# A change to a kernel

A Trainium2 kernel in Tile for eight cores. Each change is traced through the code before it is run; then its result is given, and at the end why.

## The inputs

From the reference program:

~~~python
kernel_name = 'mk_adaln_d1_jaxref_r8_9707ab'
~~~

The reference program's inputs, by name, type and shape, before any split over the cores:

~~~text
L0_attn_x: bfloat16 [4, 512, 256]
L0_attn_Wq_down: bfloat16 [256, 48]
L0_attn_q_norm_w: bfloat16 [48]
L0_attn_Wq_up: bfloat16 [48, 2048]
L0_attn_Wq_rope: bfloat16 [256, 1024]
L0_attn_Wkv_down: bfloat16 [256, 64]
L0_attn_kv_norm_w: bfloat16 [64]
L0_attn_Wk_up: bfloat16 [64, 2048]
L0_attn_Wv_up: bfloat16 [64, 2048]
L0_attn_Wk_rope: bfloat16 [256, 1024]
L0_attn_Wout: bfloat16 [2048, 256]
L0_ffn_gate_w: bfloat16 [16, 256]
L0_ffn_W1: bfloat16 [16, 176, 256]
L0_ffn_W2: bfloat16 [16, 256, 176]
L0_ffn_W3: bfloat16 [16, 176, 256]
L0_ffn_Ws1: bfloat16 [352, 256]
L0_ffn_Ws2: bfloat16 [256, 352]
L0_ffn_Ws3: bfloat16 [352, 256]
L0_c: bfloat16 [4, 256]
L0_wmod: bfloat16 [256, 1536]
~~~

## The kernel

This version passes the check below. Parts that the changes do not touch are left out, as marked.

~~~python
import numpy as np
import concourse.bass as bass
from concourse import mybir
from concourse.libnrt import (
    TRN2_NUM_CORES_PER_NODE,
    PhysicalAddress,
    get_dma_mask_from_physical,
    logical_to_physical_core_id,
)
F = mybir.ActivationFunctionType
A = mybir.AluOpType
X = mybir.AxisListType.X
f32, bf, f16 = mybir.dt.float32, mybir.dt.bfloat16, mybir.dt.float16
ALL = ("core_a", "core_b", "hbm")
SCALE = 192.0 ** -0.5
RC_MIN, RC_MAX = 1e-30, 1e28
def input_shard_spec():
    return {
        "L0_attn_x": (("core_a", "core_b"), "hbm", None),
        "L0_c": (("core_a", "core_b"), None),
        "L0_attn_Wq_up": (None, ALL),
        "L0_attn_Wk_up": (None, ALL),
# ... lines 23 to 31 left out
def _rope_table():
# ... lines 33 to 38 left out
    cos, sin = np.tile(cos, (2, 1)), np.tile(sin, (2, 1))
# ... lines 40 to 44 left out
def kernel(tc, ins, outs):
    nc = tc.nc
    I = {k[3:]: v for k, v in ins.items()}
# ... lines 48 to 51 left out
    ) as ps, tc.tile_pool(
        name="dr", bufs=1, space=bass.MemoryType.DRAM
    ) as dr:
        def S(shape, dt, name):
            return sb.tile(shape, dt, name=name)
        def W(shape, dt, name, bufs=3):
            return wk.tile(shape, dt, name=name, tag=name, bufs=bufs)
        def P(shape, tag, bufs, dt=f32):
            return ps.tile(shape, dt, name="p_" + tag, tag=tag, bufs=bufs)
        def rpow(dst, src, e, pool=False):
            if not pool:
                nc.scalar.activation(dst, src, F.Ln, bias=eps[:, e : e + 1])
                nc.scalar.activation(dst, dst, F.Exp, scale=-0.5)
                return
            e = (1e-5, 1e-6)[e - 1]
            nc.vector.tensor_scalar(out=dst, in0=src, scalar1=e, scalar2=None, op0=A.add)
            nc.gpsimd.tensor_tensor(out=dst, in0=dst, in1=nhalf[:, 0 : dst.shape[1]], op=A.pow)
        def view(n):
            return I[n].rearrange("(k p) m -> p k m", p=128)
# ... lines 71 to 93 left out
        def unit(dst, perm=False):
            nc.gpsimd.affine_select(
                out=dst,
                in_=dst,
                compare_op=A.not_equal,
                fill=1.0,
                base=-1 if perm else 0,
                pattern=[[-2, 64], [1, 2]] if perm else [[-1, 128]],
                channel_multiplier=1,
            )
# ... lines 104 to 117 left out
        L = {}
# ... lines 119 to 139 left out
        KO = S([128, 16, 256], f16, "KO")
        KP = S([128, 16, 256], f16, "KP")
        VO = S([128, 2, 65], f16, "VO")
        VP = S([128, 2, 65], f16, "VP")
# ... lines 144 to 152 left out
        yo = [S([128, 256], bf, f"yo{t}") for t in range(2)]
        y_all = [S([128, 8, 256], bf, f"y_all{t}") for t in range(2)]
        nhalf = S([128, 4], f32, "nhalf")
        nc.gpsimd.memset(nhalf[:], -0.5)
        ones = S([128, 1], f32, "ones")
        nc.gpsimd.memset(ones[:], 1.0)
        eps = S([128, 3], f32, "eps")
        for i, v in enumerate((0.0, 1e-5, 1e-6)):
# ... lines 161 to 165 left out
        CE = [S([128, 3, 8, 128], f16, f"CE{t}") for t in range(2)]
        unit(idb[:])
        unit(idh[:, 0, :])
        unit(idh[:, 1, :], perm=True)
        with tc.collective(
            replica_groups=[list(range(8))],
            shared_outs=[fl_all[:], y_redo[0][:], y_redo[1][:], pm_all[:], pv_all[:], KP[:], VP[:], wt_all[:], w2_all[:], w2l_all[:], y_all[0][:], y_all[1][:]],
            sems=15,
        ) as cc:
            sem = list(cc.sems)
            def sigmoid(dst, src, shape, by_silu):
                nz = W(shape, f32, "nz")
                if by_silu:
                    sm_ = W(shape, f32, "zs")
                    nc.vector.tensor_scalar(out=nz[:], in0=src, scalar1=-80.0, scalar2=None, op0=A.max)
                    nc.vector.tensor_tensor(out=sm_[:], in0=nz[:], in1=nz[:], op=A.mult)
                    nc.vector.tensor_scalar(
                        out=sm_[:], in0=sm_[:], scalar1=1e-12, scalar2=2e-6, op0=A.is_lt, op1=A.mult
                    )
                    nc.vector.tensor_tensor(out=nz[:], in0=nz[:], in1=sm_[:], op=A.add)
                    nc.scalar.activation(sm_[:], nz[:], F.Silu)
                    nc.vector.reciprocal(nz[:], nz[:])
                    yield
                    nc.vector.tensor_tensor(out=dst, in0=sm_[:], in1=nz[:], op=A.mult)
                    return
                nc.vector.tensor_scalar(out=nz[:], in0=src, scalar1=-1.0, scalar2=80.0, op0=A.mult, op1=A.min)
                nc.scalar.activation(nz[:], nz[:], F.Exp)
                yield
                nc.vector.tensor_scalar(out=nz[:], in0=nz[:], scalar1=1.0, scalar2=None, op0=A.add)
                nc.vector.reciprocal(dst, nz[:])
            sc = S([128, 2], f16, "sc")
            modc = S([128, 8], f32, "modc")
            def modulation(col, blks):
# ... lines 199 to 210 left out
                nc.vector.tensor_scalar(
                    out=modc[:, col + 2 : col + 4], in0=pm[:, 2:4], scalar1=1.0, scalar2=None, op0=A.add
                )
            def modulate(eng, dst, pt, mod0, dt):
                s_, b_ = modc[:, mod0 + 2 + dt : mod0 + 3 + dt], modc[:, mod0 + dt : mod0 + dt + 1]
                if eng is nc.scalar:
                    nc.scalar.activation(dst, pt, F.Identity, bias=b_, scale=s_)
                else:
                    nc.vector.tensor_scalar(out=dst, in0=pt, scalar1=s_, scalar2=b_, op0=A.mult, op1=A.add)
            KOv = KO[:].rearrange("p (a b) t -> p a b t", b=2)
            cosb = tab[:, 0, :].unsqueeze(1).to_broadcast([128, 2, 256])
            sinb = tab[:, 1, :].unsqueeze(1).to_broadcast([128, 2, 256])
            def rope_raw(n, j):
                xr = P([128, 2, 256], "r", 2)
                for c in range(2):
                    m0 = (2 * j + c) * 128
                    for k in range(2):
                        nc.tensor.matmul(
                            xr[:, c, :], lhsT=wr[n][:, k, m0 : m0 + 128], rhs=hT[:, k, :], start=(k == 0), stop=(k == 1)
                        )
                return xr
            def rope_terms(xr):
                t1 = W([128, 2, 256], f16, "t1")
                t2 = W([128, 2, 256], f16, "t2")
                nc.vector.tensor_tensor(out=t1[:], in0=xr[:], in1=cosb, op=A.mult)
                nc.vector.tensor_tensor(out=t2[:], in0=xr[:], in1=sinb, op=A.mult)
                return t1, t2
            def key_rope(j, t1, t2):
                z = P([128, 2, 256], "s", 2)
                zf = z[:].rearrange("p c t -> p (c t)")
                nc.tensor.matmul(zf, lhsT=idh[:, 0, :], rhs=t1[:].rearrange("p c t -> p (c t)"), start=True, stop=False)
                nc.tensor.matmul(zf, lhsT=idh[:, 1, :], rhs=t2[:].rearrange("p c t -> p (c t)"), start=False, stop=True)
                js = slice(2 * j, 2 * j + 2)
                nc.scalar.copy(KOv[0:64, js, 0, :], z[0:64])
                nc.scalar.copy(KOv[64:128, js, 1, :], z[64:128])
            E_ = mybir.EngineType
            with tc.manual_schedule(engines={E_.PE, E_.Activation, E_.DVE}):
                wps = P([128, 512], "s", 2)
                for _ in range(9):
                    nc.tensor.matmul(wps[:], lhsT=warm[:, 0:128], rhs=warm[:], start=True, stop=True)
                st = S([128, 2, 6], f32, "st")
                mv = S([128, 2, 2], f32, "mv")
# ... lines 253 to 257 left out
                nc.vector.bn_aggr(mv[:, 1, :], st[:, 1, :])
                nc.vector.tensor_scalar(out=nz[:], in0=cT[:], scalar1=-1.0, scalar2=80.0, op0=A.mult, op1=A.min)
                rpow(rs[:], mv[:, :, 1], 1)
                nc.scalar.activation(nz[:], nz[:], F.Exp)
                xhs = []
                for t in range(2):
                    xh = W([128, 256], f32, "xh", 2)
                    nc.vector.tensor_scalar(
                        out=xh[:], in0=x[:, t, :], scalar1=mv[:, t, 0:1], scalar2=rs[:, t : t + 1],
                        op0=A.subtract, op1=A.mult,
                    )
                    xhs.append(xh)
                nc.vector.tensor_scalar(out=nz[:], in0=nz[:], scalar1=1.0, scalar2=None, op0=A.add)
                nc.vector.reciprocal(nz[:], nz[:])
                nc.vector.tensor_tensor(out=sc[:], in0=nz[:], in1=cT[:], op=A.mult)
                hT = S([128, 2, 256], f16, "hT")
                pts = [P([128, 256], "r", 2) for dt in range(2)]
# ... lines 275 to 280 left out
                for dt in range(2):
                    modulate(nc.scalar if dt else nc.vector, hT[:, dt, :], pts[dt][:], 0, dt)
                pd = P([128, 2, 112], "t", 1)
                for t in range(2):
# ... lines 285 to 360 left out
                for j in range(4):
                    js = slice(2 * j, 2 * j + 2)
                    nc.gpsimd.tensor_copy(KOv[64:128, js, 0, :], ckvT[64:128, :].unsqueeze(1).to_broadcast([64, 2, 256]))
                    nc.gpsimd.tensor_copy(KOv[0:64, js, 1, :], ckvT[0:64, :].unsqueeze(1).to_broadcast([64, 2, 256]))
                inc = cc.remote_dma_broadcast_einops(
                    pm_all[:], pm_[:], remote_sem=sem[0], repeat="R p f -> S p R f"
                )
                cc.wait_inc(sem[0], inc, acquire=[pm_all[:]])
                node = TRN2_NUM_CORES_PER_NODE
                phys_of = [logical_to_physical_core_id(lg, 0, trn_type="TRN2") for lg in range(node)]
# ... lines 371 to 373 left out
                for part in ((0, 1, 2), (3, 4)):
                    for arm in tc.SwitchCoreId([mybir.EngineType.Pool], n=node):
# ... lines 376 to 378 left out
                        for q in part:
                            src, dst = pieces[q]
                            cc.remote_dma_fused(
                                [
                                    bass.RemoteDMATransfer(
                                        dma_engine_mask=mask,
                                        srcs=[src],
                                        dsts=[bass.Dst(dst, rid=pa.rid, pnc=pa.pnc, write_sem=sem[1 + q].sem)],
                                        alu_op=bass.HOSTGEN_ALU_COPY,
                                    )
                                ]
                            )
                for q, (src, dst) in enumerate(pieces):
                    cc.wait_inc(sem[1 + q], 16, acquire=[dst])
                inc = cc.remote_dma_broadcast_einops(
                    pv_all[:], pv[:], remote_sem=sem[11], repeat="R p f -> S p R f"
                )
                cc.wait_inc(sem[11], inc, acquire=[pv_all[:]])
                def prepare13(i):
                    n = "13"[i]
                    pt = P([128, 2, 396], "to"[i], 1, bf)
                    for dt in range(2):
                        for t in range(4):
                            m = 128 if t < 3 else 12
                            nc.tensor.transpose(
                                pt[:, dt, t * 128 : t * 128 + m], L[n][0:m, t, dt * 128 : dt * 128 + 128], idb[0:m, 0:m]
                            )
                    nc.scalar.copy(wt[:, i, :, :], pt[:])
                    if i:
                        inc = cc.remote_dma_broadcast_einops(
                            wt_all[:], wt[:].rearrange("p a k f -> p (a k f)"), remote_sem=sem[6],
                            repeat="R p f -> S p R f",
                        )
                        cc.wait_inc(sem[6], inc, acquire=[wt_all[:]])
                def prepare2():
                    pt = P([128, 3, 256], "t", 1, bf)
                    ptl = P([12, 256], "o", 1, bf)
                    for dt in range(2):
                        for t in range(3):
                            nc.tensor.transpose(
                                pt[:, t, dt * 128 : dt * 128 + 128], L2[:, dt, t * 128 : t * 128 + 128], idb[:]
                            )
                        nc.tensor.transpose(ptl[:, dt * 128 : dt * 128 + 128], L2[:, dt, 384:396], idb[:])
                    nc.vector.tensor_copy(w2[:], pt[:])
                    nc.vector.tensor_copy(w2l[:], ptl[:])
                    inc = cc.remote_dma_broadcast_einops(
                        w2_all[:], w2[:].rearrange("p a f -> p (a f)"), remote_sem=sem[7], repeat="R p f -> S p R f"
                    )
                    cc.wait_inc(sem[7], inc, acquire=[w2_all[:]])
                    inc = cc.remote_dma_broadcast_einops(
                        w2l_all[:], w2l[:], remote_sem=sem[8], repeat="R p f -> S (R p) f"
                    )
                    cc.wait_inc(sem[8], inc, acquire=[w2l_all[:]])
                QS = S([128, 16, 256], f16, "QS")
                tq = []
                def query_stack(j):
                    t1, t2 = tq[j]
                    if j == 0:
                        zz = P([128, 2, 2, 256], "s", 2)
                    for c in range(2):
                        pr = 2 * j + c
                        z = zz[:, c] if j == 0 else P([128, 2, 256], "r", 2)[:]
                        mh = pm_all[:, pr, :]
                        nc.tensor.matmul(z[64:128, 0, :], lhsT=mh[:, 0:64], rhs=cqT[:], start=True, stop=True)
                        for b, sl in ((0, slice(0, 64)), (1, slice(64, 128))):
                            nc.tensor.matmul(z[sl, b, :], lhsT=idh[:, 0, sl], rhs=t1[:, c, :], start=True, stop=False)
                            nc.tensor.matmul(z[sl, b, :], lhsT=idh[:, 1, sl], rhs=t2[:, c, :], start=False, stop=True)
                        nc.tensor.matmul(z[0:64, 1, :], lhsT=mh[:, 64:128], rhs=cqT[:], start=True, stop=True)
                        if c:
                            nc.scalar.copy(QS[:, 2 * pr : 2 * pr + 2, :], z)
                        else:
                            nc.vector.tensor_copy(QS[:, 2 * pr : 2 * pr + 2, :], z)
                x1 = [S([128, 256], f32, f"x1{t}") for t in range(2)]
                h2 = [S([128, 2, 128], f16, f"h2{t}") for t in range(2)]
                OT = [S([128, 8, 128], f16, f"OT{t}") for t in range(2)]
                ts_ = [slice(0, 128), slice(128, 256)]
                pes, ons = {}, {}
                rcs = S([128, 8, 4], f32, "rcs")
                def scores(t, pr):
                    sp = P([128, 2, 4, 128], "s", 2)
                    for b in range(2):
                        h = 2 * pr + b
                        for kt in range(4):
                            kk = (KO if kt < 2 else KP)[:, h, ts_[kt % 2]]
                            nc.tensor.matmul(sp[:, b, kt, :], lhsT=kk, rhs=QS[:, h, ts_[t]], start=True, stop=True)
                    pe = W([128, 2, 4, 128], bf, "pe", 6)
                    nc.scalar.activation(pe[:], sp[:], F.Exp, scale=SCALE)
                    pes[t, pr] = pe
                def attend(t, j):
                    po = P([128, 4, 65], "o", 1)
                    for i in range(4):
                        for kt in range(4):
                            vv = (VO if kt < 2 else VP)[:, kt % 2, :]
                            nc.tensor.matmul(
                                po[:, i, :], lhsT=pes[t, 2 * j + i // 2][:, i % 2, kt, :], rhs=vv,
                                start=(kt == 0), stop=(kt == 3),
                            )
                    rc = rcs[:, 4 * t + j, :]
                    nc.vector.tensor_scalar(out=rc, in0=po[:, :, 64], scalar1=1e-37, scalar2=None, op0=A.max)
                    nc.vector.reciprocal(rc, rc)
                    on = W([128, 4, 64], f16, "on")
                    nc.vector.tensor_tensor(
                        out=on[:], in0=po[:, :, 0:64], in1=rc.unsqueeze(2).to_broadcast([128, 4, 64]), op=A.mult
                    )
                    ons[t, j] = on
                def flip(t, j):
                    pt = P([128, 2, 128], "t", 1, f16)
                    onv = ons[t, j][:].rearrange("p (c b) d -> p c (b d)", c=2)
                    for c in range(2):
                        nc.tensor.transpose(pt[:, c, :], onv[:, c, :], idh[:, 0, :])
                    nc.vector.tensor_copy(OT[t][:, 2 * j : 2 * j + 2, :], pt[:])
# ... lines 490 to 492 left out
                gwT = S([128, 2, 16], bf, "gwT")
                def late_modulation():
                    modulation(4, (3, 4))
                    nc.gpsimd.tensor_copy(scb[:], sc[:].unsqueeze(2).to_broadcast([128, 2, 128]))
                    pg = P([128, 2, 256], "r", 2)
                    for i, blk in enumerate((2, 5)):
                        for k in range(2):
                            nc.tensor.matmul(
                                pg[:, i, :], lhsT=scb[:, k, :], rhs=wmod[:, k, blk * 256 : blk * 256 + 256],
                                start=(k == 0), stop=(k == 1),
                            )
                    nc.scalar.copy(gab[:], pg[:])
                    ptg = P([128, 2, 16], "t", 1, bf)
                    for dt in range(2):
                        nc.tensor.transpose(ptg[:, dt, :], gw[:, dt * 128 : dt * 128 + 128], idb[0:16, 0:16])
                    nc.vector.tensor_copy(gwT[:], ptg[:])
                def residual_gate(i):
                    g_, s_ = gab[:, i, :], gsg[:, i, :]
                    nc.vector.tensor_scalar(out=s_, in0=g_, scalar1=0.0, scalar2=2.0, op0=A.is_ge, op1=A.mult)
                    nc.vector.scalar_tensor_tensor(out=g_, in0=s_, scalar=-1.0, in1=g_, op0=A.add, op1=A.mult)
                    nc.vector.tensor_scalar(out=g_, in0=g_, scalar1=0.25, scalar2=None, op0=A.max)
                    nc.vector.scalar_tensor_tensor(out=g_, in0=s_, scalar=-1.0, in1=g_, op0=A.add, op1=A.mult)
                def middle(t):
                    pa_ = P([128, 256], "r", 2)
                    for pr in range(8):
                        nc.tensor.matmul(
                            pa_[:], lhsT=OT[t][:, pr, :], rhs=pv_all[:, pr, :], start=(pr == 0), stop=(pr == 7)
                        )
                    yield
                    nc.vector.tensor_tensor(out=x1[t][:], in0=pa_[:], in1=gab[:, 0, :], op=A.mult)
                    nc.vector.tensor_tensor(out=x1[t][:], in0=x1[t][:], in1=x[:, t, :], op=A.add)
                    st = W([128, 6], f32, "bnst")
                    mv = W([128, 2], f32, "bnmv")
                    nc.vector.bn_stats(st[:], x1[t][:])
                    nc.vector.bn_aggr(mv[:], st[:])
                    rs = W([128, 1], f32, "rstd")
                    rpow(rs[:], mv[:, 1:2], 1, True)
                    yield
                    xh = W([128, 256], f32, "xh", 2)
                    nc.vector.tensor_scalar(
                        out=xh[:], in0=x1[t][:], scalar1=mv[:, 0:1], scalar2=rs[:], op0=A.subtract, op1=A.mult
                    )
                    yield
# ... lines 536 to 539 left out
                    for dt in range(2):
                        modulate(nc.scalar if t and dt else nc.vector, h2[t][:, dt, :], pt[:, dt, :], 4, dt)
                    yield
                    pl = P([128, 16], "t", 1)
# ... lines 544 to 548 left out
                    g8 = W([128, 8], f32, "g8")
                    nc.gpsimd.memset(g8[:], -1.0)
                    nc.vector.tensor_reduce(
                        out=g8[:, 0:4], in_=sg[:].rearrange("p (g e) -> p g e", e=4), axis=X, op=A.max
                    )
                    m8 = W([128, 8], f32, "m8")
                    nc.vector.max(m8[:], g8[:])
                    ms = W([128, 16], f32, "ms")
                    nc.vector.scalar_tensor_tensor(
# ... lines 558 to 560 left out
                        in1=sg[:].rearrange("p (g e) -> p g e", e=4),
                        op0=A.is_ge,
                        op1=A.mult,
                    )
                    n8 = W([128, 8], f32, "n8")
                    cb = W([128, 16], f32, "cb")
                    sm = W([128, 1], f32, "sm")
                    cmb = W([128, 16], f16, "cmb")
                    nc.vector.max(n8[:], ms[:])
                    nc.vector.scalar_tensor_tensor(
                        out=cb[:], in0=ms[:], scalar=n8[:, 3:4], in1=ms[:], op0=A.is_ge, op1=A.mult, accum_out=sm[:]
                    )
                    nc.vector.reciprocal(sm[:], sm[:])
                    nc.vector.tensor_scalar(out=cmb[:], in0=cb[:], scalar1=sm[:], scalar2=None, op0=A.mult)
                    yield
                    ptc = P([16, 128], "t", 1, f16)
# ... lines 577 to 580 left out
                    cd = dr.tile([2, 8, 128], f16, name=f"cd{t}")
                    nc.sync.dma_start(out=cd[:].rearrange("e r q -> r e q"), in_=cmT[:])
                    for i, e, p0, p1 in ((0, 0, 0, 128), (1, 0, 0, 48), (1, 1, 48, 128), (2, 1, 0, 96)):
                        nc.sync.dma_start(
                            out=CE[t][p0:p1, i], in_=cd[e].unsqueeze(0).to_broadcast([p1 - p0, 8, 128])
                        )
                    yield
# ... lines 588 to 590 left out
                def pool_work():
                    for t in range(2):
                        nc.gpsimd.memset(CE[t][96:128, 2], 1.0)
                    for ak in range(4):
                        nc.gpsimd.tensor_copy(
                            wl[:, ak], wt_all[:].rearrange("p r (k f) -> p k r f", k=4)[:, ak, :, 384:396]
                        )
                tiles = [(r, t) for t in range(3) for r in range(8)]
                groups = [tiles[i : i + 4] for i in range(0, 24, 4)] + [[(-1, 3)]]
                py, hps, g1s = {}, {}, {}
                def hidden(t, gi, copy=False):
                    grp = groups[gi]
                    hp = P([128, 2, 4, 128], "s", 2)
                    for a in range(2):
                        for i, (r, ti) in enumerate(grp):
                            for k in range(2):
                                if r >= 0:
                                    lw, m = wv[:, r, a, k, ti * 128 : ti * 128 + 128], 128
                                else:
                                    lw, m = wl[:, 2 * a + k].rearrange("p r f -> p (r f)"), 96
                                nc.tensor.matmul(
                                    hp[0:m, a, i, :], lhsT=lw, rhs=h2[t][:, k, :], start=(k == 0), stop=(k == 1)
                                )
                    u = W([128, 4, 128], f16, "u", 6)
                    n = len(grp)
                    nc.scalar.activation(u[0:m, 0:n, :], hp[0:m, 0, 0:n, :], F.Silu)
                    h3 = hp[0:m, 1, 0:n, :]
                    if copy:
                        hs = W([128, 4, 128], f16, "h3", 6)
                        nc.scalar.copy(hs[0:m, 0:n, :], h3)
                        h3 = hs[0:m, 0:n, :]
                    hps[t, gi] = h3, u, m
                def product(t, gi):
                    h3, u, m = hps[t, gi]
                    n = len(groups[gi])
                    g1 = W([128, 4, 128], f16 if n == 4 else bf, "g1" if n == 4 else "gl", 8 if n == 4 else 2)
                    nc.vector.tensor_tensor(out=g1[0:m, 0:n, :], in0=h3, in1=u[0:m, 0:n, :], op=A.mult)
                    g1s[t, gi] = g1, m
                def combine(t, gi, eng=nc.vector):
                    grp = groups[gi]
                    if (t, gi) not in g1s:
                        product(t, gi)
                    g1, m = g1s[t, gi]
                    if len(grp) == 4:
                        g = W([128, 4, 128], bf, "g")
                        ce = CE[t][:].rearrange("p i r q -> p (i r) q")[:, 4 * gi : 4 * gi + 4, :]
                        eng.tensor_tensor(out=g[:], in0=g1[:], in1=ce, op=A.mult)
                    else:
                        g = g1
                    if t not in py:
                        py[t] = P([128, 256], "ot"[t], 1), [0]
                    y, done = py[t]
                    for i, (r, ti) in enumerate(grp):
                        rw = w2v[:, r, ti, :] if r >= 0 else w2l_all[:]
                        nc.tensor.matmul(y[:], lhsT=g[0:m, i, :], rhs=rw, start=(done[0] == 0), stop=(done[0] == 24))
                        done[0] += 1
                def finish(t, dest, rsem):
                    y = py[t][0]
                    yt = W([128, 256], f32, "yt")
                    nc.vector.tensor_tensor(out=yt[:], in0=y[:], in1=gab[:, 1, :], op=A.mult)
                    nc.vector.tensor_tensor(out=yo[t][:], in0=yt[:], in1=x1[t][:], op=A.add)
                    inc = cc.remote_dma_broadcast_einops(
                        dest[:], yo[t][:], remote_sem=rsem, repeat="R p f -> S p R f"
                    )
                    cc.wait_inc(rsem, inc, acquire=[dest[:]])
                    nc.sync.dma_start(
                        out=out.rearrange("b s d -> (b s) d").rearrange("(r t p) d -> t p r d", r=8, t=2)[t],
                        in_=dest[:],
                    )
                flt = S([1, 8], f32, "flt")
                fli = S([1, 1], mybir.dt.int32, "fli")
                def range_check():
                    lim = W([128, 2], f32, "lim")
                    rv = rcs[:].rearrange("p a b -> p (a b)")
                    nc.vector.tensor_reduce(out=lim[:, 0:1], in_=rv, axis=X, op=A.min)
                    nc.vector.tensor_reduce(out=lim[:, 1:2], in_=rv, axis=X, op=A.max)
                    bad = W([128, 2], f32, "bad")
                    nc.vector.tensor_scalar(out=bad[:, 0:1], in0=lim[:, 0:1], scalar1=RC_MIN, scalar2=None, op0=A.is_lt)
                    nc.vector.tensor_scalar(out=bad[:, 1:2], in0=lim[:, 1:2], scalar1=RC_MAX, scalar2=None, op0=A.is_gt)
                    yield
                    pf = P([1, 2], "t", 1)
                    nc.tensor.matmul(pf[:], lhsT=ones[:], rhs=bad[:], start=True, stop=True)
                    nc.vector.tensor_reduce(out=fl[:], in_=pf[:], axis=X, op=A.add)
                    inc = cc.remote_dma_broadcast_einops(
                        fl_all[:], fl[:], remote_sem=sem[12], repeat="R p f -> S p (R f)"
                    )
                    cc.wait_inc(sem[12], inc, acquire=[fl_all[:]])
                    yield
                    nc.vector.tensor_reduce(out=flt[:, 0:1], in_=fl_all[:], axis=X, op=A.add)
                    nc.vector.tensor_scalar(out=fli[:], in0=flt[:, 0:1], scalar1=1.0, scalar2=None, op0=A.min)
                    yield
                def safe_scores(t, pr):
                    pe = W([128, 2, 4, 128], bf, "pe", 6)
                    for b in range(2):
                        h = 2 * pr + b
                        sp = P([128, 2, 256], "s", 2)
                        for i, kk in enumerate((KO, KP)):
                            nc.tensor.matmul(sp[:, i, :], lhsT=QS[:, h, ts_[t]], rhs=kk[:, h, :], start=True, stop=True)
                        nm = W([128, 1], f32, "nm")
                        nc.vector.tensor_reduce(
                            out=nm[:], in_=sp[:].rearrange("p a k -> p (a k)"), axis=X, op=A.max
                        )
                        nc.vector.tensor_scalar(out=nm[:], in0=nm[:], scalar1=-SCALE, scalar2=None, op0=A.mult)
                        w = W([128, 4, 128], bf, "wsafe")
                        nc.scalar.activation(
                            w[:].rearrange("p a k -> p (a k)"), sp[:].rearrange("p a k -> p (a k)"), F.Exp,
                            scale=SCALE, bias=nm[:],
                        )
                        pt = P([128, 4, 128], "r", 2, bf)
                        for kt in range(4):
                            nc.tensor.transpose(pt[:, kt, :], w[:, kt, :], idb[:])
                        nc.vector.tensor_copy(pe[:, b], pt[:])
                    pes[t, pr] = pe
                tq.append(rope_terms(xq[0]))
                xq.append(rope_raw("q", 1))
                prepare13(0)
                tq.append(rope_terms(xq[1]))
                query_stack(0)
                xq.append(rope_raw("q", 2))
                prepare13(1)
                tq.append(rope_terms(xq[2]))
                scores(0, 0)
                query_stack(1)
                scores(0, 1)
                xq.append(rope_raw("q", 3))
                tq.append(rope_terms(xq[3]))
                scores(0, 2)
                attend(0, 0)
                query_stack(2)
                scores(0, 3)
                flip(0, 0)
                query_stack(3)
                scores(0, 4)
                attend(0, 1)
                scores(0, 5)
                late_modulation()
                flip(0, 1)
                scores(0, 6)
                attend(0, 2)
                prepare2()
                pool_work()
                scores(0, 7)
                flip(0, 2)
                m0, m1, chk = middle(0), middle(1), range_check()
                scores(1, 0)
                attend(0, 3)
                residual_gate(0)
                scores(1, 1)
                flip(0, 3)
                scores(1, 2)
                next(m0)
                attend(1, 0)
                next(m0)
                scores(1, 3)
                flip(1, 0)
                scores(1, 4)
                attend(1, 1)
                next(m0)
                scores(1, 5)
                flip(1, 1)
                next(m0)
                scores(1, 6)
                next(m0)
                attend(1, 2)
                next(m0)
                next(m0)
                scores(1, 7)
                flip(1, 2)
                next(m0)
                hidden(0, 0, True)
                attend(1, 3)
                hidden(0, 1, True)
                next(m0)
                next(m0)
                flip(1, 3)
                next(m1)
                next(m1)
                hidden(0, 2, True)
                hidden(0, 3, True)
                product(0, 0)
                next(m1)
                product(0, 1)
                hidden(0, 4, True)
                next(m1)
                next(m1)
                product(0, 2)
                next(chk)
                product(0, 3)
                hidden(0, 5, True)
                next(m1)
                next(m1)
                product(0, 4)
                hidden(0, 6)
                next(m1)
                product(0, 6)
                product(0, 5)
                hidden(1, 0, True)
                next(chk)
                combine(0, 0)
                combine(0, 1)
                hidden(1, 1, True)
                combine(0, 2)
                next(m1)
                next(m1)
                residual_gate(1)
                product(1, 0)
                hidden(1, 2)
                combine(0, 3)
                product(1, 1)
                combine(0, 4)
                product(1, 2)
                hidden(1, 3)
                combine(0, 5)
                combine(0, 6)
                finish(0, y_all[0], sem[9])
                product(1, 3)
                hidden(1, 4)
                product(1, 4)
                hidden(1, 5)
                next(chk)
                product(1, 5)
                hidden(1, 6)
                product(1, 6)
                combine(1, 0)
                combine(1, 1)
                combine(1, 2)
                combine(1, 3)
                combine(1, 4)
                combine(1, 5)
                combine(1, 6)
                finish(1, y_all[1], sem[10])
            bad = nc.values_load(fli[0:1, 0:1], min_val=0, max_val=1)
            with tc.If(bad > 0):
                py.clear(), hps.clear(), g1s.clear()
                for t in range(2):
                    for j in range(4):
                        for c in range(2):
                            safe_scores(t, 2 * j + c)
                        attend(t, j)
                        flip(t, j)
                    for _ in middle(t):
                        pass
                    for g in range(7):
                        hidden(t, g)
                        combine(t, g)
                    finish(t, y_redo[t], sem[13 + t])
~~~

## The check

Each version is built for the chip and then run in the instruction-level simulator with its race detector on. The run must end, and the outputs must be finite and agree with the reference within bounds. A version can fail by a data race, a semaphore race, a deadlock, NaN or inf, wrong values, a read of memory that it has not written, or a refusal by the build. The simulator fills memory that was never written with NaN and refuses most reads of bytes that still belong to an earlier tile. Tile gives a tile its slot at its first write; tiles of one tag take their slots in the order in which the code first writes them, while other ready work may be reordered; a deadlock over slots is found when the kernel is built. The race detector takes semaphore waits and drains, with what follows from them, as order. Queue order serves between TensorE's matmuls and transposes, except in the row-tile case below; on another engine it does not order a compute instruction's write after an earlier compute instruction's read, whatever the distance. It also counts as data races, when nothing orders them, two engines on one PSUM bank and 32-partition quadrant, reads included; two matmuls from different row tiles of one tiling mode into one bank and quadrant; and two Pool instructions in which different Q7 cores both read or both write the same 16 partitions, the cores being counted from each operand's start partition. A wait on an engine's compute instruction covers its earlier compute instructions. Most reads of SBUF or PSUM bytes last written under another tensor's name are refused, padding included.

## Change 1, to the kernel above

~~~diff
--- before.py
+++ after.py
@@ -220,8 +220,8 @@
             KOv = KO[:].rearrange("p (a b) t -> p a b t", b=2)
             cosb = tab[:, 0, :].unsqueeze(1).to_broadcast([128, 2, 256])
             sinb = tab[:, 1, :].unsqueeze(1).to_broadcast([128, 2, 256])
-            def rope_raw(n, j):
-                xr = P([128, 2, 256], "r", 2)
+            def rope_raw(n, j, tag="r"):
+                xr = P([128, 2, 256], tag, 2 if tag == "r" else 1)
                 for c in range(2):
                     m0 = (2 * j + c) * 128
                     for k in range(2):
@@ -433,6 +433,7 @@
                 tq = []
                 def query_stack(j):
                     t1, t2 = tq[j]
+                    zs = []
                     if j == 0:
                         zz = P([128, 2, 2, 256], "s", 2)
                     for c in range(2):
@@ -444,10 +445,15 @@
                             nc.tensor.matmul(z[sl, b, :], lhsT=idh[:, 0, sl], rhs=t1[:, c, :], start=True, stop=False)
                             nc.tensor.matmul(z[sl, b, :], lhsT=idh[:, 1, sl], rhs=t2[:, c, :], start=False, stop=True)
                         nc.tensor.matmul(z[0:64, 1, :], lhsT=mh[:, 64:128], rhs=cqT[:], start=True, stop=True)
-                        if c:
-                            nc.scalar.copy(QS[:, 2 * pr : 2 * pr + 2, :], z)
-                        else:
-                            nc.vector.tensor_copy(QS[:, 2 * pr : 2 * pr + 2, :], z)
+                        zs.append(z)
+                        if j:
+                            stack_copy(j, c, z)
+                    if not j:
+                        for c in range(2):
+                            stack_copy(j, c, zs[c])
+                def stack_copy(j, c, z):
+                    pr = 2 * j + c
+                    (nc.scalar.copy if c else nc.vector.tensor_copy)(QS[:, 2 * pr : 2 * pr + 2, :], z)
                 x1 = [S([128, 256], f32, f"x1{t}") for t in range(2)]
                 h2 = [S([128, 2, 128], f16, f"h2{t}") for t in range(2)]
                 OT = [S([128, 8, 128], f16, f"OT{t}") for t in range(2)]
@@ -508,10 +514,10 @@
                     nc.vector.tensor_copy(gwT[:], ptg[:])
                 def residual_gate(i):
                     g_, s_ = gab[:, i, :], gsg[:, i, :]
-                    nc.vector.tensor_scalar(out=s_, in0=g_, scalar1=0.0, scalar2=2.0, op0=A.is_ge, op1=A.mult)
-                    nc.vector.scalar_tensor_tensor(out=g_, in0=s_, scalar=-1.0, in1=g_, op0=A.add, op1=A.mult)
-                    nc.vector.tensor_scalar(out=g_, in0=g_, scalar1=0.25, scalar2=None, op0=A.max)
-                    nc.vector.scalar_tensor_tensor(out=g_, in0=s_, scalar=-1.0, in1=g_, op0=A.add, op1=A.mult)
+                    nc.gpsimd.tensor_scalar(out=s_, in0=g_, scalar1=0.0, scalar2=2.0, op0=A.is_ge, op1=A.mult)
+                    nc.gpsimd.scalar_tensor_tensor(out=g_, in0=s_, scalar=-1.0, in1=g_, op0=A.add, op1=A.mult)
+                    nc.gpsimd.tensor_scalar(out=g_, in0=g_, scalar1=0.25, scalar2=None, op0=A.max)
+                    nc.gpsimd.scalar_tensor_tensor(out=g_, in0=s_, scalar=-1.0, in1=g_, op0=A.add, op1=A.mult)
                 def middle(t):
                     pa_ = P([128, 256], "r", 2)
                     for pr in range(8):
@@ -597,7 +603,7 @@
                         )
                 tiles = [(r, t) for t in range(3) for r in range(8)]
                 groups = [tiles[i : i + 4] for i in range(0, 24, 4)] + [[(-1, 3)]]
-                py, hps, g1s = {}, {}, {}
+                py, hps, g1s, gs = {}, {}, {}, {}
                 def hidden(t, gi, copy=False):
                     grp = groups[gi]
                     hp = P([128, 2, 4, 128], "s", 2)
@@ -626,17 +632,11 @@
                     g1 = W([128, 4, 128], f16 if n == 4 else bf, "g1" if n == 4 else "gl", 8 if n == 4 else 2)
                     nc.vector.tensor_tensor(out=g1[0:m, 0:n, :], in0=h3, in1=u[0:m, 0:n, :], op=A.mult)
                     g1s[t, gi] = g1, m
-                def combine(t, gi, eng=nc.vector):
+                def combine(t, gi):
                     grp = groups[gi]
-                    if (t, gi) not in g1s:
-                        product(t, gi)
-                    g1, m = g1s[t, gi]
-                    if len(grp) == 4:
-                        g = W([128, 4, 128], bf, "g")
-                        ce = CE[t][:].rearrange("p i r q -> p (i r) q")[:, 4 * gi : 4 * gi + 4, :]
-                        eng.tensor_tensor(out=g[:], in0=g1[:], in1=ce, op=A.mult)
-                    else:
-                        g = g1
+                    if (t, gi) not in gs:
+                        weigh(t, gi)
+                    g, m = gs[t, gi]
                     if t not in py:
                         py[t] = P([128, 256], "ot"[t], 1), [0]
                     y, done = py[t]
@@ -644,6 +644,18 @@
                         rw = w2v[:, r, ti, :] if r >= 0 else w2l_all[:]
                         nc.tensor.matmul(y[:], lhsT=g[0:m, i, :], rhs=rw, start=(done[0] == 0), stop=(done[0] == 24))
                         done[0] += 1
+                def weigh(t, gi, eng=nc.vector):
+                    grp = groups[gi]
+                    if (t, gi) not in g1s:
+                        product(t, gi)
+                    g1, m = g1s[t, gi]
+                    if len(grp) == 4:
+                        g = W([128, 4, 128], bf, "g", 8)
+                        ce = CE[t][:].rearrange("p i r q -> p (i r) q")[:, 4 * gi : 4 * gi + 4, :]
+                        eng.tensor_tensor(out=g[:], in0=g1[:], in1=ce, op=A.mult)
+                    else:
+                        g = g1
+                    gs[t, gi] = g, m
                 def finish(t, dest, rsem):
                     y = py[t][0]
                     yt = W([128, 256], f32, "yt")
@@ -704,60 +716,61 @@
                 tq.append(rope_terms(xq[0]))
                 xq.append(rope_raw("q", 1))
                 prepare13(0)
+                query_stack(0)
+                scores(0, 0)
                 tq.append(rope_terms(xq[1]))
-                query_stack(0)
-                xq.append(rope_raw("q", 2))
+                xq.append(rope_raw("q", 2, "t"))
+                scores(0, 1)
+                query_stack(1)
+                tq.append(rope_terms(xq[2]))
                 prepare13(1)
-                tq.append(rope_terms(xq[2]))
-                scores(0, 0)
-                query_stack(1)
-                scores(0, 1)
-                xq.append(rope_raw("q", 3))
-                tq.append(rope_terms(xq[3]))
                 scores(0, 2)
+                xq.append(rope_raw("q", 3, "t"))
+                scores(0, 3)
                 attend(0, 0)
                 query_stack(2)
-                scores(0, 3)
+                tq.append(rope_terms(xq[3]))
+                late_modulation()
+                scores(0, 4)
                 flip(0, 0)
                 query_stack(3)
-                scores(0, 4)
+                scores(0, 5)
                 attend(0, 1)
-                scores(0, 5)
-                late_modulation()
-                flip(0, 1)
                 scores(0, 6)
-                attend(0, 2)
                 prepare2()
                 pool_work()
                 scores(0, 7)
-                flip(0, 2)
+                attend(0, 2)
+                flip(0, 1)
                 m0, m1, chk = middle(0), middle(1), range_check()
                 scores(1, 0)
                 attend(0, 3)
+                flip(0, 2)
                 residual_gate(0)
                 scores(1, 1)
                 flip(0, 3)
                 scores(1, 2)
                 next(m0)
+                next(m0)
+                scores(1, 3)
                 attend(1, 0)
-                next(m0)
-                scores(1, 3)
+                scores(1, 4)
                 flip(1, 0)
-                scores(1, 4)
+                next(m0)
+                scores(1, 5)
                 attend(1, 1)
                 next(m0)
-                scores(1, 5)
+                next(m0)
+                scores(1, 6)
                 flip(1, 1)
                 next(m0)
-                scores(1, 6)
-                next(m0)
+                next(m0)
+                residual_gate(1)
+                scores(1, 7)
                 attend(1, 2)
                 next(m0)
-                next(m0)
-                scores(1, 7)
+                hidden(0, 0, True)
                 flip(1, 2)
-                next(m0)
-                hidden(0, 0, True)
                 attend(1, 3)
                 hidden(0, 1, True)
                 next(m0)
@@ -773,55 +786,57 @@
                 hidden(0, 4, True)
                 next(m1)
                 next(m1)
+                weigh(0, 0)
                 product(0, 2)
-                next(chk)
-                product(0, 3)
                 hidden(0, 5, True)
                 next(m1)
                 next(m1)
-                product(0, 4)
                 hidden(0, 6)
-                next(m1)
-                product(0, 6)
-                product(0, 5)
+                weigh(0, 1)
+                combine(0, 0)
+                next(m1)
+                combine(0, 1)
                 hidden(1, 0, True)
-                next(chk)
-                combine(0, 0)
-                combine(0, 1)
+                weigh(0, 2)
+                combine(0, 2)
                 hidden(1, 1, True)
-                combine(0, 2)
-                next(m1)
-                next(m1)
-                residual_gate(1)
+                next(m1)
+                next(m1)
+                weigh(0, 3)
+                combine(0, 3)
                 product(1, 0)
                 hidden(1, 2)
-                combine(0, 3)
+                next(chk)
+                weigh(0, 4)
+                combine(0, 4)
                 product(1, 1)
-                combine(0, 4)
                 product(1, 2)
                 hidden(1, 3)
                 combine(0, 5)
                 combine(0, 6)
-                finish(0, y_all[0], sem[9])
                 product(1, 3)
                 hidden(1, 4)
+                finish(0, y_all[0], sem[9])
                 product(1, 4)
                 hidden(1, 5)
-                next(chk)
+                weigh(1, 0)
+                combine(1, 0)
                 product(1, 5)
                 hidden(1, 6)
-                product(1, 6)
-                combine(1, 0)
+                weigh(1, 1)
                 combine(1, 1)
                 combine(1, 2)
                 combine(1, 3)
+                product(1, 6)
+                combine(1, 6)
                 combine(1, 4)
                 combine(1, 5)
-                combine(1, 6)
                 finish(1, y_all[1], sem[10])
+                next(chk)
+                next(chk)
             bad = nc.values_load(fli[0:1, 0:1], min_val=0, max_val=1)
             with tc.If(bad > 0):
-                py.clear(), hps.clear(), g1s.clear()
+                py.clear(), hps.clear(), g1s.clear(), gs.clear()
                 for t in range(2):
                     for j in range(4):
                         for c in range(2):
~~~

### Trace

1. The diff, hunk by hunk.
 - `rope_raw` gains `tag`; tag "t" is taken with one slot.
 - `query_stack(0)` delays both copies of `zz` until all its matmuls; `stack_copy` is new.
 - `residual_gate` moves from `nc.vector` to `nc.gpsimd`, on `gab` and `gsg`.
 - `combine` splits off `weigh`; new dict `gs`; tag "g" gets 8 slots.
 - The emission order changes from rope to finish; `residual_gate(1)` comes earlier, `chk` later.
 - The redo branch also clears `gs`.

2. `rope_raw("q", 2, "t")`: the tile is [128,2,256] f32, 2048 B, one bank, the tag's single slot. Does another "t" tile start before it is read? `prepare13(0)` takes "t" before it and is read by `nc.scalar.copy(wt[:, i, :, :], pt[:])`. After it come `scores(0,1)` ("s") and `query_stack(1)` ("r"), then `rope_terms(xq[2])` reads it. `prepare13(1)` uses "o". The q3 tile is followed by `scores(0,3)` "s", `attend(0,0)` "o", `query_stack(2)` "r", then `rope_terms(xq[3])`. Only then come `late_modulation` and `flip(0,0)` with "t". Closed.

3. `query_stack(0)`: `zz` is [128,2,2,256] f32, 4096 B, two banks; `zz[:, c]` is one whole bank. DVE copies bank 0 and ScalarE bank 1, so they do not collide. `pr` is recomputed as `2 * j + c`, giving QS rows 0:2 and 2:4. `stack_copy` is defined before the first call of `query_stack`. For j>0, two "r" tiles are copied one by one as before; xq0 and xq1 have been read by `rope_terms` by then.

4. Are QS rows written before `scores` reads them? scores(0,0) and (0,1) need pr 0 and 1, from stack 0. scores(0,2) and (0,3) follow stack 1. scores(0,4) follows stack 2, whose pr are 4 and 5. scores(0,5) needs only pr 5; stack 3 (pr 6, 7) precedes it and so precedes scores(0,6). `tq[j]` is appended before each `query_stack(j)`; t1/t2 have three slots with at most two live.

5. Tag "pe", six slots. After scores(0,3) there are 4 live; attend(0,0) leaves 2; scores(0,5) makes 4; attend(0,1) leaves 2; scores(0,7) makes 4; attend(0,2) leaves 2; scores(1,0) makes 3; attend(0,3) leaves 1; scores(1,3) makes 4. The rest never exceeds 4. Tag "on", three slots: attend(0,1) and (0,2) are live before flip(0,1), then (0,2) and (0,3). Two at most.

6. `residual_gate` on Pool: `gab` and `gsg` are used as SBUF operands with scalar immediates, f32 as far as the printed use shows (their allocations are left out). The Trainium skill bars GpSimd only from PSUM, and `gab` is filled by `nc.scalar.copy(gab[:], pg[:])`, where only `pg` is PSUM. Can the in-place chain race? Instruction 2 reads `s_` from 1, so its wait also covers 1's read of `g_`. Instruction 3 reads 2's `g_`, instruction 4 reads 3's. Every operand starts at the same partition, so each Q7 core keeps its own sixteen. The values are the same: |g|, floor 0.25, sign back. `late_modulation` precedes gate 0, which precedes the `middle` step that reads `gab[:, 0, :]`; gate 1 precedes both `finish` calls.

7. Could Pool stall behind a wait that needs the gate? The Pool waits before gate 0 are for sem 6, 7 and 8. Their sends come from `prepare13(1)` and `prepare2`, which need TensorE, ScalarE and DVE work that does not read the gated `gab`. All cores run one order. No cycle arises.

8. Counts of `next(m0)`: new 2, 1, 2, 2, 1, 2, that is 10; old also 10. `hidden(0,0)` follows the eighth in both. `next(m1)`: 2, 1, 2, 2, 1, 2, again 10; `hidden(1,0)` follows the eighth in both. `weigh(0,0)` follows all ten of m0, `weigh(1,0)` all ten of m1, so CE is written by then. `chk`: three calls, and the generator has three yields.

9. Does a flip meet a live "t" tile of `middle`? flip(1,1) moves to between steps 5 and 6, flip(1,2) to between 8 and 9. Parts of `middle` are left out, so the exact stops cannot be shown. On the printed lines, modulate's reads end before a yield, `pl` starts after it, `sigmoid` reads its source before its own yield, and `ptc` starts after the `cmb` yield. Nothing printed shows a conflict.

10. `py[1]` takes "t" at `combine(1,0)`, after the last m1 step. `pf` in `chk` also takes "t", now after `finish(1, ...)` has read `y`. `py[0]` takes "o" after attend(1,3). Both close.

11. Tag "s" has two slots, and `hidden(0,6)` has no copy: `h3` stays in PSUM until `product(0,6)`, now inside `combine(0,6)`, after `hidden(1,3)`. Does this lock? One slot remains. hidden(1,0) uses it and frees it through Silu and its copy; hidden(1,1) likewise. hidden(1,2) holds it until `product(1,2)`, which precedes hidden(1,3). hidden(1,3) takes it, and `combine(0,5)`, `combine(0,6)` need no further "s" tile. product(0,6) then frees the first, and product(1,3) precedes hidden(1,4). This works if a released slot may be reused out of order, and Tile allocates from a free pool. A strict rotation would make hidden(1,1) wait for product(0,6), behind `product(1,1)` on DVE; the allocator is not described as such a rotation.

12. Tag "u", six slots: after hidden(1,1) the live ones are 03, 04, 05, 06, 10, 11, exactly six. `weigh(0,3)` calls product(0,3) and product(1,0) follows before hidden(1,2). "h3" at that moment has 03, 04, 05, 10, 11: five. "g1" peaks at five or so of eight.

13. "g": 1024 B per slot, five more slots, 5 KiB per partition; the total cannot be formed from the printed lines. Each group is weighed once per t, `g = g1` for the 96-row group, and all seven groups are combined, so `done` runs 0 to 24. The order 3, 6, 4, 5 for t=1 does not change start on 0 or stop on 24. `gs.clear()` makes the redo branch weigh anew.

14. Weighing: no printed line breaks order, values or bounds. The riskiest new access is the long PSUM hold of `hidden(0,6)`, closed by `hidden(1,0, True)` and `hidden(1,1, True)` freeing the other slot and by `product(1,2)` before `hidden(1,3)`. The remaining doubt is a build deadlock there or in the unprinted steps of `middle`. The forecast is a pass.

Verdict before the run: it passes the check (chance of passing: 70 in 100).

### Result

The version was refused by the build.

~~~text
ValueError: I-1406: Engine Pool is invalid for TensorScalarPtr instruction. Must be DVE. A scalar_tensor_tensor runs only on the Vector engine (DVE), and the compiler refuses the program. Use nc.vector.scalar_tensor_tensor
~~~

## Trying a fix

The message refuses a `scalar_tensor_tensor` issued on Pool: its instruction, TensorScalarPtr, must be on DVE. Change 1 turned all four instructions of `residual_gate` to `nc.gpsimd`; the second and fourth are that operation, and no other printed line issues it there. Step 6 weighed memory and order, not which engine may run the operation. A repair can supply the sign product in an operation Pool takes, such as the `nc.gpsimd.tensor_tensor` of `rpow`. That has no scalar for the -1.0, so the sign must be complete beforehand. With s = (g >= 0) - 0.5, s*g is |g|/2; its maximum with 0.125, times 4, is 2|g| floored at 0.5; times s it is g with magnitude floored at 0.25. Returning two lines to `nc.vector` would also build, but would undo half the move.

~~~diff
--- before.py
+++ after.py
@@ -515,8 +515,8 @@
                 def residual_gate(i):
                     g_, s_ = gab[:, i, :], gsg[:, i, :]
-                    nc.gpsimd.tensor_scalar(out=s_, in0=g_, scalar1=0.0, scalar2=2.0, op0=A.is_ge, op1=A.mult)
-                    nc.gpsimd.scalar_tensor_tensor(out=g_, in0=s_, scalar=-1.0, in1=g_, op0=A.add, op1=A.mult)
-                    nc.gpsimd.tensor_scalar(out=g_, in0=g_, scalar1=0.25, scalar2=None, op0=A.max)
-                    nc.gpsimd.scalar_tensor_tensor(out=g_, in0=s_, scalar=-1.0, in1=g_, op0=A.add, op1=A.mult)
+                    nc.gpsimd.tensor_scalar(out=s_, in0=g_, scalar1=0.0, scalar2=-0.5, op0=A.is_ge, op1=A.add)
+                    nc.gpsimd.tensor_tensor(out=g_, in0=s_, in1=g_, op=A.mult)
+                    nc.gpsimd.tensor_scalar(out=g_, in0=g_, scalar1=0.125, scalar2=4.0, op0=A.max, op1=A.mult)
+                    nc.gpsimd.tensor_tensor(out=g_, in0=s_, in1=g_, op=A.mult)
                 def middle(t):
                     pa_ = P([128, 256], "r", 2)
~~~

No `scalar_tensor_tensor` is left on Pool, and the gate still takes four instructions there. All new factors are powers of two, so the values stay the same, and a zero still gives +0.25. Each instruction reads its predecessor's output on the same partitions. What remains is what the refusal may have hidden: Pool's acceptance of `tensor_scalar`, the 5 KiB more for tag "g", and the slots of "s" and "t". A pass is more likely than not. Chance of passing: 76 in 100.

The patched version passed the check.

The build accepts the patched version and the check passes, so Pool takes `tensor_scalar` and `tensor_tensor` here, and the values stay within bounds. The patch cures the fault, keeps the whole gate on Pool at four instructions and adds no order. `s_` now holds ±0.5; no other printed line reads `gsg`. The run does not show bitwise equality with the old gate, and the patched version was not run on a chip.

## Why change 1 failed

What decides the case is a rule on the operation, not on its operands: a scalar_tensor_tensor runs only on the Vector engine. The rule comes from the build's message. Before the change the same two operations stood as `nc.vector.scalar_tensor_tensor`, and that choice of engine is what made them legal.

On a chip. The build refuses this version, so no program exists and nothing reaches a chip.

The trace in hindsight. Step 6 went wrong. It says "The Trainium skill bars GpSimd only from PSUM" and takes that as licence for all four moved instructions. The diff showed two kinds of operation changing engine. The printed kernel before the change uses `nc.gpsimd` for `tensor_tensor`, `tensor_copy`, `memset` and `affine_select`, while every printed scalar_tensor_tensor is on `nc.vector`. That was a sign to doubt the move, though not proof of a refusal: `tensor_scalar` also stood only on `nc.vector` in the printed lines, and the patched version runs it on Pool.

Step 7 also errs where it names Pool waits for sem 6, 7 and 8. By default `cc.wait_inc` executes nothing and holds no engine; this core's later accesses to the acquired buffers wait for the count. Of the three, Pool waits before gate 0 only for sem 6, through the read of `wt_all` in `pool_work`; no printed Pool instruction there reads `w2_all` or `w2l_all`. The step's conclusion that no cycle arises is not harmed by this, and the patched version ran to its end.

Step 14 builds on step 6. Its forecast of a pass is false, and so is its claim that only a build deadlock was left to doubt: the build refused an opcode on its engine.

To carry over. When a change moves instructions to another engine, check each opcode for legality on that engine separately from operand memory; a scalar_tensor_tensor cannot move to Pool.
